# A change to a kernel

A Trainium2 kernel in raw Bass. Each change is traced through the code before it is run; then its result is given, and at the end why.

## The inputs

From the reference program:

~~~python
kernel_name = 'mk_adaln_d1_jaxref_r8_700f6c'
~~~

The reference program's inputs, by name, type and shape:

~~~text
L0_attn_hidden_states: float32 [4, 1024, 128]
L0_attn_Wqkv: float32 [384, 128]
L0_attn_bqkv: float32 [384]
L0_attn_Wd: float32 [128, 128]
L0_attn_bd: float32 [128]
L0_ffn_Wq: float32 [512, 128]
L0_ffn_keys: float32 [4, 128, 2, 64]
L0_ffn_down_embed: float32 [2048, 128]
L0_ffn_up_embed: float32 [2048, 128]
L0_ffn_Wg: float32 [512, 128]
L0_ffn_Wu: float32 [512, 128]
L0_ffn_Wd: float32 [128, 512]
L0_c: float32 [4, 128]
L0_wmod: float32 [128, 768]
~~~

## The kernel

This version passes the check below. Parts that the changes do not touch are left out, as marked.

~~~python
import concourse.bass as bass
from concourse import mybir
from contextlib import ExitStack
F32 = mybir.dt.float32
BF16 = mybir.dt.bfloat16
U32 = mybir.dt.uint32
ALU = mybir.AluOpType
ACT = mybir.ActivationFunctionType
AX = mybir.AxisListType
B, S, D = 4, 1024, 128
P = 128
NI = S // P
H, HD = 16, 8
G2 = H // 2
SCALE = HD ** -0.5
EPS = 1e-5
INTER, RH, NKEY, NEXP, TOPK = 512, 4, 128, 2048, 8
HALF = 64
NB = 32
NC = P // NB
KR = 48
NCH = NEXP // NKEY
# ... lines 23 to 28 left out
C_ID, C_MASK, C_BONES = 0, P, 2 * P
# ... lines 30 to 35 left out
def constants():
# ... lines 37 to 41 left out
    hh, d, g2 = row // 64, row // 8 % 8, row % 8
    c[row, C_BONES + 2 * g2 + hh] = 1.0
# ... lines 44 to 51 left out
def adaln_block(nc, x, wqkv, bqkv, wd, bd, wq, keys, down, up, wg, wu, wd2, cc, wmod, cst_in, out):
    ctx = ExitStack()
    with ctx:
        def sb(name, shape, dt=F32, at=ctx):
            return at.enter_context(nc.sbuf_tensor(name, shape, dt))
# ... lines 57 to 60 left out
        qs_d = dram("qs_d", [B, 2, KR, G2, S], BF16)
        ks_d = dram("ks_d", [B, 2, KR, G2, S], BF16)
        ed_d = dram("ed_d", [4, P, G2, 2, P], F32)
        dT_d = dram("dT_d", [P, NCH, D], F32)
# ... lines 65 to 69 left out
        onesb = sb("onesb", [1, P], BF16)
        ones1 = sb("ones1", [1, P])
        a_all = sb("a_all", [P, B, NI, H, HD + 1])
        ident = cst[:, C_ID:C_ID + P]
        pb = [ctx.enter_context(nc.psum_tensor(f"pb{i}", [P, 1024], F32)) for i in range(4)]
        names = (
            "w_first", "w_in", "c_ready", "wt_ps", "wt_sb", "silu_c", "scb", "mod_ps", "mod_sb", "setup_dve", "bias_ps", "bcol_sb",
# ... lines 77 to 90 stand in the diff
            ins.then_inc(own, 1)
            eng.wait_ge(own, count[0])
        def run(parts):
            for _ in parts:
                pass
        def wait_alone(eng, what, value, passed):
            eng.wait_ge(s[what], value)
            eng.sem_inc(s[passed], 1)
        att = ExitStack()
        kall = sb("kall", [P, B, G2, S], BF16, at=att)
# ... lines 101 to 106 stand in the diff
        xin = sb("xin", [P, B, NI, D], at=prep)
        stage = sb("stage", [P, 5, S], at=prep)
        wnat = stage[:, :, :].rearrange("p f (t d) -> p (f t) d", d=D)
        wrow = sb("wrow", [1, 3 * D], at=prep)
        brow = sb("brow", [1, 4, P], at=prep)
        wvp = sb("wvp", [1, 3, 4, D], BF16, at=prep)
        onesk = sb("onesk", [2, S], BF16, at=prep)
# ... lines 114 to 128 left out
        dT = sb("dT", [P, NCH, D], at=over)
        over.close()
        qkp = sb("qkp", [P, 2, 3, S], BF16, at=prep)
        prep.close()
        qm = sb("qm", [P, 2, 2, G2, P], BF16, at=att)
        ed = sb("ed", [P, 4, G2, 2, P], at=att)
        et = sb("et", [P, 2, 8, P], at=att)
        mraw = sb("mraw", [P, 2, 2, G2, 2], at=att)
        mfin = sb("mfin", [P, G2, 2], at=att)
        esub = sb("esub", [P, 2, 2, H], at=att)
        es = sb("es", [P, 2, 2, H], at=att)
        rts = sb("rts", [P, 4, P], at=att)
        rsb = sb("rsb", [P, 2, 2, H, HD + 1], at=att)
        rdn = sb("rdn", [P, 2, 2 * H], at=att)
        rdb = sb("rdb", [P, NB], at=att)
        rn = sb("rn", [P, 2, 2, H, HD], at=att)
        rr = sb("rr", [P, 2, H, HD], at=att)
        xb = cst[:, C_COS:C_COS + 2 * NB * NB].rearrange("p (e j i) -> p e j i", e=2, j=NB)
        zb = sb("zb", [P, 2, NB, NB], at=att)
        tb = sb("tb", [P, NB, NB], at=att)
        vt = sb("vt", [P, 2 * H, NB], at=att)
        att.close()
# ... lines 151 to 182 left out
        iotac = sb("iotac", [P, NCH, P // NT], BF16, at=ffn)
        grid = sb("grid", [P, B * RH * TOPK * TOPK], at=ffn)
        down_s = sb("down_s", [P, NCH, D], at=ffn)
        up_s = sb("up_s", [P, NCH, D], at=ffn)
        hotx = sb("hotx", [P, NT, NCH, P // NT], BF16, at=ffn)
        r4 = sb("r4", [P, 3, 2, NT, NCH, P // NT], BF16, at=ffn)
        hoty = sb("hoty", [P, 2, NT, NKEY], BF16, at=ffn)
        su = sb("su", [P, NCH, B, P], at=ffn)
# ... lines 191 to 206 left out
        for s_ in range(STEPS):
# ... lines 208 to 216 left out
        def chunk(s_, bb, n):
            return chunk_list.index((s_, bb, n))
        def slot(s_, bb, n):
            return chunk_at.index(chunk(s_, bb, n))
# ... lines 221 to 223 left out
        def blocks(i, n):
            res = []
            for k in range(4):
                for hh in range(2):
                    g2, j = (4 * n + k, i) if n < 2 else (4 * (n % 2) + k, (n - 2) // 2)
                    res.append((hh * 4 + k, g2, hh, j))
            return res
        def max_units(s_):
            i = block_of(s_)
            res = []
            for c0 in range(0, (i + 1) * P, 512):
# ... lines 235 to 237 left out
                res += [(g0, together, c0, w) for g0 in range(0, G2, together)]
# ... lines 239 to 242 left out
        for s_ in range(STEPS):
# ... lines 244 to 260 left out
        for s_ in range(STEPS):
            i = block_of(s_)
            for bb in range(2):
# ... lines 264 to 270 left out
                for at, n in mine:
                    ends = (at, n) == mine[-1]
                    sums_at[at].append((s_, bb, n, ends))
                    if n >= 2:
                        used_by.append(("r_done", 2 * s_ + bb + 1) if ends else ("av_done", 1 + sum(1 for u in used_by if u[0] == "av_done")))
# ... lines 276 to 288 left out
        def bank_free(eng, kind, which):
            at = turn_of[kind, which] - 2
            if at >= 0:
                if turns[at][0] == "e":
                    eng.wait_ge(s["exp_done"], turns[at][1] + 1)
# ... lines 294 to 298 left out
        at = 0
# ... lines 300 to 327 left out
        pick = ident.rearrange("p (q n) -> p q n", q=4)[:, :, 0:HD + 1]
        q_ld = ("q_ld0", "q_ld1")
        x_ld = ("x_ld0", "x_ld1")
        parts_st = (("q_st0", "q_st1"), ("k_st0", "k_st1"))
        ka_ld = ("ka_ld0", "ka_ld1")
        ed_st = ("ed_st0", "ed_st1")
        def edn(s_, bb):
            return 2 * (s_ % 2) + bb
        def spread_w(q):
            return pb[2][:, (q % 2) * 512:(q % 2) * 512 + 512].rearrange("p (j c g) -> p j c g", g=P // NT, c=NCH)
# ... lines 338 to 344 left out
        def _(sp):
            def ld(dst, src, group="w_in"):
                sp.dma_start(dst, src).then_inc(s[group], 16)
# ... lines 348 to 364 left out
            ld(wnat[:, 24:24 + NCH, :], down.rearrange("(c p) d -> p c d", p=P))
# ... lines 366 to 368 left out
            sp.wait_ge(s["c_ready"], 2)
            for hh in range(2):
                sp.dma_start(kall[64 * hh + KR:64 * hh + KR + 2, :, :, :].rearrange("p b g n -> p (b g) n"),
                             onesk[:, :].unsqueeze(1).broadcast_to([2, B * G2, S])).then_inc(s["k1_ld"], 16)
            sp.wait_ge(s["wt_sb"], (24 + NCH) // 4)
            sp.dma_start(dT_d, dT[:, :, :]).then_inc(s["dT_st"], 16)
            def load_qa(s_):
                i = block_of(s_)
                for bb in range(2):
                    for hh in range(2):
                        sp.dma_start(qa[64 * hh:64 * hh + KR, s_ % 2, bb, :, :], qs_d[batch(s_, bb), hh, :, :, i * P:(i + 1) * P]).then_inc(s[q_ld[s_ % 2]], 16)
            def load_pair(pr):
                sp.wait_ge(s[parts_st[0][pr]], 16 * 24)
                load_qa(pr)
                sp.wait_ge(s[parts_st[1][pr]], 16 * 24)
                for bb in range(2):
                    b = batch(pr, bb)
                    for hh in range(2):
                        sp.dma_start(kall[64 * hh:64 * hh + KR, b, :, 0:P], ks_d[b, hh, :, :, 0:P]).then_inc(s[ka_ld[pr]], 16)
            for b in range(B):
                for qk, dst, order in ((0, qs_d, (0, 0, 1, 1, 0, 2)), (1, ks_d, (0, 1, 0, 1, 2, 0))):
                    sp.wait_ge(s["parts"], 2 * b + qk + 1)
                    for hh in range(2):
                        for r, part in enumerate(order):
                            sp.dma_start(dst[b, hh, r * HD:(r + 1) * HD, :, :].rearrange("d g s -> (d g) s"),
                                         qkp[64 * hh:64 * hh + 64, qk, part, :]).then_inc(s[parts_st[qk][b // 2]], 16)
                    if (b, qk) == (2, 0):
                        sp.wait_ge(s["c_ready"], 5)
                        load_pair(0)
            load_pair(1)
            for b in range(B):
                for hh in range(2):
                    sp.dma_start(kall[64 * hh:64 * hh + KR, b, :, P:S], ks_d[b, hh, :, :, P:S]).then_inc(s["kb_ld"], 16)
            for s_ in range(STEPS):
                if s_ + 2 < STEPS:
# ... lines 404 to 410 stand in the diff
                for bb in range(2):
                    sp.wait_ge(s[ed_st[bb]], 16 * (s_ + 1))
                    for c in range(NC):
                        sp.dma_start(xb[c * NB + bb * H:c * NB + (bb + 1) * H, s_ % 2, :, :],
                                     ed_d[edn(s_, bb), c * NB:(c + 1) * NB, :, :, c * NB:(c + 1) * NB].rearrange("j g e i -> (g e) j i")
                                     ).then_inc(s[x_ld[s_ % 2]], 16)
            sp.wait_ge(s["e_lg"], CHUNKS)
            for b in range(B):
                sp.dma_start(xs[:, b, 0:1, :], x[b, 0:P].rearrange("(i p) d -> p i d", p=P)).then_inc(s["xa_ld"], 16)
            sp.wait_ge(s["dT_st"], 16)
            sp.dma_start(down_s[:, :, :], dT_d).then_inc(s["tab_ld"], 16)
            sp.dma_start(up_s[:, :, :], up.rearrange("(c p) d -> p c d", p=P)).then_inc(s["tab_ld"], 16)
            for b in range(B):
                sp.dma_start(xs[:, b, 1:NI, :], x[b, P:S].rearrange("(i p) d -> p i d", p=P)).then_inc(s["xr_ld"], 16)
            for i in range(NI):
                sp.wait_ge(s["out_ready"], i + 1)
                sp.dma_start(out[:, i * P:(i + 1) * P, :].rearrange("b p d -> p b d"), xs[:, :, i, :]).then_inc(s["out_st"], 16)
            sp.wait_ge(s["out_st"], 16 * NI)
        @block.gpsimd
        def _(g):
            nc.gpsimd.memset(ones1[:, :], 1.0).then_inc(s["c_ready"], 1)
            nc.gpsimd.memset(onesk[:, :], 1.0).then_inc(s["c_ready"], 1)
# ... lines 433 to 439 stand in the diff
            def clear_inverse(ss):
                if ss >= 2:
# ... lines 442 to 452 stand in the diff
                g.wait_ge(s[x_ld[par]], 16 * 2 * NC * (ss // 2 + 1))
                nc.gpsimd.tensor_tensor(xb[:, par, :, :], xb[:, par, :, :], rdb[:, :].unsqueeze(1).broadcast_to([P, NB, NB]), ALU.mult).then_inc(s["xb_ready"], 1)
            def right_side(ss):
                i, pr, par = block_of(ss), ss % 2, ss % 2
                to = rn[:, par, :, :, :]
                g.wait_ge(s["es_ready"], ss + 1)
                if ss >= 2:
                    g.wait_ge(s["px_done"], 4 * (ss - 1))
                lk(nc.gpsimd.tensor_tensor(to, a_all[:, 2 * pr:2 * pr + 2, i, :, 0:HD], es[:, par, :, :].unsqueeze(3).broadcast_to([P, 2, H, HD]), ALU.mult))
                g.wait_ge(s["r_evac"], 2 * ss + 2)
                lk(nc.gpsimd.tensor_tensor(to, to, rsb[:, par, :, :, 0:HD], ALU.add))
# ... lines 464 to 471 stand in the diff
        @block.scalar
        def _(a):
            a.wait_ge(s["w_first"], 16 * setup_in["w_first"])
            nc.scalar.activation(sc[:, :], cT[:, :], ACT.Silu).then_inc(s["silu_c"], 1)
            def weights_turned(n):
                a.wait_ge(s["wt_ps"], n + 1)
                to = wT[:, 4 * n:4 * n + 4, :] if n < 6 else dT[:, 4 * n - 24:4 * n - 20, :]
                nc.scalar.activation(to, pb[n % 4][:, 0:512].rearrange("p (t d) -> p t d", d=D), ACT.Copy).then_inc(s["wt_sb"], 1)
# ... lines 480 to 497 left out
            for n in range(1, (24 + NCH) // 4):
# ... lines 499 to 508 left out
            def exponents(k):
                s_, bb, n = chunk_list[k]
                a.wait_ge(s["e_lg"], k + 1)
                src = turn_bank("e", k)[:, :].rearrange("p (e k i) -> p e k i", e=2, k=4)
                if n < 2:
                    if n == 0 and s_ >= 2:
                        a.wait_ge(s["acc_done"], 3 * (s_ - 1))
                    dst = ed[:, edn(s_, bb), 4 * n:4 * n + 4, :, :].rearrange("p k e i -> p e k i")
# ... lines 517 to 521 left out
                nc.scalar.activation(dst, src, ACT.Exp, scale=SCALE).then_inc(s["exp_done"], 1)
# ... lines 523 to 554 left out
            def turn_normed(i):
                a.wait_ge(s["var2"], i + 1)
                nc.scalar.activation(sd2[:, :], rs2[:, :], ACT.Sqrt).then_inc(s["sd2"], 1)
                a.wait_ge(s["h2T_ps"], i + 1)
                nc.scalar.activation(h2T[:, :, :].rearrange("p b n -> p (b n)"), pb[0][:, 0:512], ACT.Copy).then_inc(s["h2T_sb"], 1)
            def gates(i, cs=range(4)):
                for c in cs:
                    a.wait_ge(s["gu_ps"], 4 * i + c + 1)
                    if c >= 2:
                        a.wait_ge(s["act"], 4 * i + c - 1)
                    nc.scalar.activation(sg[:, c % 2, :], pair(c)[:, 0:512], ACT.Silu).then_inc(s["sg"], 1)
            def queries(i):
# ... lines 567 to 583 stand in the diff
                if g_ in first:
                    diagonal_weights(first.index(g_))
                if chunk_at[g_] is not None:
                    exponents(chunk_at[g_])
                sums_out(g_)
                rows_solved(g_)
                sums_back(g_)
            sums_out(LAST)
            rows_solved(LAST)
            sums_back(LAST + 1)
            turn_attention(0)
            turn_normed(0)
            gates(0, (0, 1))
            solved(STEPS - 1, 0)
            gates(0, (2, 3))
            queries(0)
# ... lines 600 to 606 stand in the diff
                if i + 1 < NI:
# ... lines 608 to 615 stand in the diff
        def _(pe):
            mm = nc.tensor.matmul
            pe.wait_ge(s["w_first"], 16 * setup_in["w_first"])
            def turn_weights(n):
                for t in range(4):
                    last = mm(pb[n % 4][:, t * P:(t + 1) * P], wnat[:, 4 * n + t, :], ident, start=True, stop=True)
                last.then_inc(s["wt_ps"], 1)
# ... lines 623 to 625 left out
            for b in range(B):
                mm(pb[b][:, 0:512], scb[:, b, :], wm[:, 0:512], start=True, stop=True)
                mm(pb[b][:, 512:768], scb[:, b, :], wm[:, 512:768], start=True, stop=True).then_inc(s["mod_ps"], 1)
            pe.wait_ge(s["w_in"], 16 * setup_in["w_in"])
            for n in range(1, (24 + NCH) // 4):
# ... lines 631 to 637 left out
            pe.wait_ge(s["wt_sb"], (24 + NCH) // 4)
            for n in range(4):
                last = mm(pb[3][:, n:n + 1], brow[0:1, n, :], ones1[0:1, 0:1], start=True, stop=True)
            last.then_inc(s["bias_ps"], 1)
            def turn(b):
# ... lines 643 to 645 left out
                for t in range(NI):
                    last = mm(pb[0][:, t * P:(t + 1) * P], hn[:, t, :], ident, start=True, stop=True)
                last.then_inc(s["hT_ps"], 1)
            def project(b, qk):
                if qk == 0:
                    pe.wait_ge(s["hT_sb"], b + 1)
                if b or qk:
                    pe.wait_ge(s["rope"], 2 * (2 * b + qk))
                for w in range(2):
                    for half in range(2):
                        last = mm(pb[1 + w][:, half * 512:(half + 1) * 512], wp[:, 2 * qk + w, :], hT[:, half * 512:(half + 1) * 512], start=True, stop=True)
                last.then_inc(s["proj"], 1)
            def values(b):
# ... lines 659 to 662 left out
                for half in range(2):
                    for part in range(3):
                        mm(pb[3][:, half * 512:(half + 1) * 512], onesb[0:1, :], wvp[0:1, part, :, :].rearrange("a t d -> a (t d)"), start=part == 0, stop=False, skip_group_check=True)
                for t in range(NI):
                    last = mm(pb[3][:, t * P:(t + 1) * P], hT[:, t * P:(t + 1) * P], wT[:, 2, :], start=False, stop=True, skip_group_check=True)
                last.then_inc(s["v_ps"], 1)
            def diagonal_logits(b):
# ... lines 670 to 672 left out
                for t in range(NI):
                    last = mm(pb[0][:, t * H:(t + 1) * H], prod[:, t * P:(t + 1) * P], cst[:, C_BONES:C_BONES + H], start=True, stop=True)
# ... lines 675 to 686 left out
            def max_job(k):
                kind, s_, bb, u = jobs[k]
                i, par = block_of(s_), s_ % 2
# ... lines 690 to 694 left out
                if kind == "turn":
                    pe.wait_ge(s["mx_ready"], turns_of[k] + 1)
                    for g2 in range(G2):
                        last = mm(pb[0][:, g2 * P:(g2 + 1) * P], mx[:, g2, :], identb[:, :], start=True, stop=True)
                    last.then_inc(s["mT_done"], 1)
                    return
                if u == 0 and bb == 0:
                    pe.wait_ge(s[q_ld[par]], 64 * (s_ // 2 + 1))
                    if s_ == 0:
                        pe.wait_ge(s["k1_ld"], 32)
                    if s_ < 2:
                        pe.wait_ge(s[ka_ld[s_]], 16 * 4)
                    if s_ == 2:
                        pe.wait_ge(s["kb_ld"], 16 * 2 * B)
                g0, count, c0, w = max_units(s_)[u]
                last_block = c0 + w == (i + 1) * P
                for m in range(count):
                    for hh in range(2):
                        place = pb[0][:, hh * 512 + m * w:hh * 512 + (m + 1) * w]
                        last = mm(place, qa[64 * hh:64 * hh + KR, par, bb, g0 + m, :], kall[64 * hh:64 * hh + KR, batch(s_, bb), g0 + m, c0:c0 + w],
                                  start=True, stop=not last_block, skip_group_check=True)
                if last_block:
                    for m in range(count):
                        for hh in range(2):
                            last = mm(pb[0][:, hh * 512 + (m + 1) * w - P:hh * 512 + (m + 1) * w], identb[:, :], maskb[:, :], start=False, stop=True, skip_group_check=True)
                last.then_inc(s["max_lg"], 1)
            def scores(which):
                s_, bb, n = chunk_list[which]
                i, par = block_of(s_), s_ % 2
                if n == 0 or n == 2:
                    pe.wait_ge(s["qm_ready"], 2 * s_ + bb + 1)
                bank_free(pe, "e", which)
# ... lines 727 to 733 stand in the diff
                    pe.wait_ge(s["rT_sb"], 2 * s_ + bb + 1)
                    bank_free(pe, "r", 2 * s_ + bb)
                    to = turn_bank("r", 2 * s_ + bb)[:, 0:H * (HD + 1)].rearrange("p (g q d) -> p g q d", g=4, q=4)
                    for g4 in range(4):
                        last = mm(to[:, g4], rts[:, g4, :], pick, start=True, stop=True)
                    last.then_inc(s["rn_ps"], 1)
            started = set()
# ... lines 741 to 750 stand in the diff
                        pe.wait_ge(s["acur"], 8 * (s_ - 1))
                    for k, g2, hh, j in blocks(i, n):
                        h = 2 * g2 + hh
                        q = h % 4
                        if n < 2:
                            lhs, rhs = cst[:, C_DZ:C_DZ + HD + 1], ed[:, edn(s_, bb), g2, hh, :]
                        else:
                            lhs, rhs = a_all[:, batch(s_, bb), j, h, :], et[:, off(s_, bb, n) % 2, k, :]
                        last = mm(rT[32 * q:32 * q + HD + 1, h // 4, :], lhs, rhs, start=(s_, bb, q) not in started, stop=True, skip_group_check=True)
# ... lines 760 to 762 left out
                    elif n >= 2:
                        last.then_inc(s["av_done"], 1)
            def multiply_inverse(ss, c):
                rows = slice(c * NB, (c + 1) * NB)
                if c == 0:
                    pe.wait_ge(s["z_ready"], ss + 1)
                    wait_alone(pe, "rn_ready", ss + 1, "passed_pe")
                    if ss:
                        pe.wait_ge(s["acur"], 8 * ss)
                else:
                    wait_alone(pe, "rr_ready", 3 * ss + c, "passed_pe")
                for bb in range(2):
                    for h in range(H):
                        right = rr[rows, bb, h, :] if c else rn[rows, ss % 2, bb, h, :]
                        last = mm(px[tile_of(c, h % 2), bb, h, :], vt[rows, bb * H + h, :], right, start=True, stop=True, skip_group_check=True)
                last.then_inc(s["px_done"], 1)
            def add_known(ss, c):
                i = block_of(ss)
                done, to = slice(0, c * NB), slice(c * NB, (c + 1) * NB)
                wait_alone(pe, "acur", 8 * ss + 2 * c, "passed_pe")
                for bb in range(2):
                    for h in range(H):
                        last = mm(pacc[tile_of(c, h % 2), bb, h, :], ed[done, edn(ss, bb), h // 2, h % 2, to], a_all[done, batch(ss, bb), i, h, 0:HD],
                                  start=True, stop=True, skip_group_check=True)
# ... lines 787 to 793 left out
            def attention_out(i):
                pe.wait_ge(s["ac_ready"], i + 1)
                if i:
                    pe.wait_ge(s["su_sb"], NCH * i)
                for t in range(B):
                    last = mm(pb[0][:, t * P:(t + 1) * P], ac[:, t, :], ident, start=True, stop=True)
                last.then_inc(s["at_ps"], 1)
                pe.wait_ge(s["at_sb"], i + 1)
                for t in range(B):
                    mm(pb[0][:, 512 + t * P:512 + (t + 1) * P], aT[:, t, :], wT[:, 3, :], start=True, stop=False)
                    for part in range(3):
                        last = mm(pb[0][:, 512 + t * P:512 + (t + 1) * P], onesb[0:1, :], bdp[0:1, part, :], start=False, stop=part == 2)
                last.then_inc(s["y_ps"], 1)
            def turn_normed(i):
                pe.wait_ge(s["h2_ready"], i + 1)
                for t in range(B):
                    last = mm(pb[0][:, t * P:(t + 1) * P], h2[:, t, :], ident, start=True, stop=True)
                last.then_inc(s["h2T_ps"], 1)
            hx = h2T[:, :, :].rearrange("p b n -> p (b n)")
            def gates(i, cs=range(4)):
                pe.wait_ge(s["h2T_sb"], i + 1)
                for c in cs:
                    if c >= 2:
                        pe.wait_ge(s["act"], 4 * i + c - 1)
                    mm(pair(c)[:, 0:512], wT[:, 8 + c, :], hx, start=True, stop=True)
                    mm(pair(c)[:, 512:1024], wT[:, 12 + c, :], hx, start=True, stop=True).then_inc(s["gu_ps"], 1)
            def queries(i):
                pe.wait_ge(s["act"], 4 * i + 4)
                for c in range(4):
                    if c >= 2:
                        pe.wait_ge(s["q_sb"], 4 * i + c - 1)
                    mm(pb[0][:, (c % 2) * 512:(c % 2) * 512 + 512], wT[:, 4 + c, :], hx, start=True, stop=True).then_inc(s["q_ps"], 1)
            def similarities(i):
                pe.wait_ge(s["q_sb"], 4 * i + 4)
                for t in range(B):
                    if t >= 2:
                        pe.wait_ge(s["sim_red"], 4 * i + t - 1)
                    for q in range(2):
                        for h in range(RH):
                            c, e = 2 * q + h // 2, h % 2
                            last = mm(pair(t)[:, e * 512 + c * P:e * 512 + (c + 1) * P], qT[64 * e:64 * e + 64, c, t, :],
                                      wT[64 * e:64 * e + 64, 20 + c, :], start=True, stop=True)
                    last.then_inc(s["sim_ps"], 1)
                    yield
            def dense_half(i):
                if i >= 2:
                    pe.wait_ge(s["out_ready"], i - 1)
                for t in range(B):
                    for c in range(4):
                        mm(acc(i)[:, t, :], hid[:, c, t, :], wT[:, 16 + c, :], start=t == 0 and c == 0, stop=True, skip_group_check=True)
            def expert_gates(i):
                pe.wait_ge(s["sim_red"], 4 * i + 4)
                for c in range(NCH):
                    if c >= 2:
                        pe.wait_ge(s["su_sb"], NCH * i + c - 1)
                    mm(pb[0][:, (c % 2) * 512:(c % 2) * 512 + 512], down_s[:, c, :], hx, start=True, stop=True).then_inc(s["su_ps"], 1)
            def spread(i, t):
                n = B * i + t
                pe.wait_ge(s["r_ready"], 3 * (n + 1))
                pe.wait_ge(s["hot_y"], n + 1)
                for k in range(QT):
                    q = QT * n + k
                    if q >= 2:
                        pe.wait_ge(s["g_ready"], q - 1)
                    for j in range(NT // QT):
                        at = k * (NT // QT) + j
                        for part in range(3):
                            last = mm(spread_w(q)[:, j].rearrange("p c g -> p (c g)"), hoty[:, n % 2, at, :],
                                      r4[:, part, n % 2, at, :, :].rearrange("p c g -> p (c g)"), start=part == 0, stop=part == 2, skip_group_check=True)
                    last.then_inc(s["w_ps"], 1)
                    yield
            def expert_sum(i, t):
                pe.wait_ge(s["g_ready"], QT * (B * i + t + 1))
                for c in range(NCH):
                    if c == NCH // 2:
                        yield
# ... lines 870 to 875 stand in the diff
                        next(others, None)
                run(others)
            for k in prologue:
                max_job(k)
            for g_ in range(LAST):
                if chunk_at[g_] is not None:
                    scores(chunk_at[g_])
# ... lines 883 to 893 left out
            turn_normed(0)
            pe.wait_ge(s["exp_done"], CHUNKS)
# ... lines 896 to 910 left out
            run(alike)
            pe.wait_ge(s["rT_sb"], 2 * STEPS)
            dense_half(0)
            multiply_inverse(STEPS - 1, 3)
            pe.wait_ge(s["tab_ld"], 32)
            expert_gates(0)
            attention_out(1)
# ... lines 918 to 926 stand in the diff
                if more:
                    queries(i + 1)
                    alike = similarities(i + 1)
                    next(alike)
                    next(alike)
                between(spread(i, 3), expert_sum(i, 2))
                if more:
                    run(alike)
                    dense_half(i + 1)
                run(expert_sum(i, 3))
                if more:
                    expert_gates(i + 1)
# ... lines 939 to 941 left out
        def _(v):
# ... lines 943 to 949 left out
            def after(ins):
                ins.then_inc(s["dve"], 1)
                n[0] += 1
            def settled():
                v.wait_ge(s["dve"], n[0])
            def statistics(b):
                for t in range(NI):
                    after(V.bn_stats(st[:, t, :], xin[:, b, t, :]))
                settled()
                for t in range(NI):
                    after(V.bn_aggr(mv[:, t, :], st[:, t, :]))
                settled()
                V.tensor_scalar(rs[:, :], mv[:, :, 1], EPS, None, ALU.add).then_inc(s["var_ready"], 1)
            def normalise(b):
# ... lines 964 to 967 left out
                for t in range(NI):
                    after(V.tensor_scalar(hn[:, t, :], xin[:, b, t, :], mv[:, t, 0:1], rs[:, t:t + 1], ALU.subtract, ALU.mult))
                settled()
                lk(V.tensor_tensor(hn[:, :, :], hn[:, :, :], mod[:, b, 1:2, :].broadcast_to([P, NI, D]), ALU.mult))
                V.tensor_tensor(hn[:, :, :], hn[:, :, :], mod[:, b, 0:1, :].broadcast_to([P, NI, D]), ALU.add).then_inc(s["h_ready"], 1)
            v.wait_ge(s["w_first"], 16 * setup_in["w_first"])
            after(V.memset(onesb[:, :], 1.0))
            v.wait_ge(s["silu_c"], 1)
            V.tensor_copy(scb[:, :, :], sc[:, :].unsqueeze(2).broadcast_to([P, B, P])).then_inc(s["scb"], 1)
            statistics(0)
            v.wait_ge(s["wt_sb"], 1)
            for qk in range(2):
                src = wT[:, qk, :].rearrange("p (g e d) -> p e d g", g=G2, e=2)
                bsrc = wrow[0:1, qk * D:(qk + 1) * D].rearrange("p (g e d) -> p e d g", g=G2, e=2)
                for w in range(2):
                    dst = wp[:, 2 * qk + w, :].rearrange("p (e d g) -> p e d g", e=2, g=G2)
                    bdst = brow[0:1, 2 * qk + w, :].rearrange("p (e d g) -> p e d g", e=2, g=G2)
                    for dd, ss in ((dst, src), (bdst, bsrc)):
                        for e in range(2):
                            if w == 0:
                                after(V.tensor_copy(dd[:, e], ss[:, e]))
                            else:
                                after(V.tensor_copy(dd[:, e, 2:8], ss[:, e, 2:8]))
                                after(V.tensor_copy(dd[:, e, 0], ss[:, e, 1]))
                                after(V.tensor_copy(dd[:, e, 1], ss[:, e, 0]))
            settled()
            vrow = (wrow[0:1, 2 * D:3 * D], wrow[0:1, 0:D])
            for part in range(3):
                after(V.tensor_copy(wvp[:, part, :, :], vrow[part % 2].unsqueeze(1).broadcast_to([1, 4, D])))
                lk(V.tensor_copy(bdp[:, part, :], bdrow[:, part % 2, :]))
                if part < 2:
                    after(V.tensor_tensor(vrow[(part + 1) % 2], vrow[part % 2], wvp[:, part, 0, :], ALU.subtract))
                    lk(V.tensor_tensor(bdrow[:, (part + 1) % 2, :], bdrow[:, part % 2, :], bdp[:, part, :], ALU.subtract))
            v.sem_inc(s["setup_dve"], 1)
            v.wait_ge(s["mod_sb"], B)
            for m in (1, 4):
                after(V.tensor_scalar(mod[:, :, m, :], mod[:, :, m, :], 1.0, None, ALU.add))
# ... lines 1005 to 1010 stand in the diff
                lk(V.tensor_tensor(tmpm[:, :, :], tmpm[:, :, :], mod[:, :, m, :], ALU.max))
                lk(V.tensor_scalar(mod[:, :, m, :], mod[:, :, m, :], 0.0, 2.0, ALU.is_ge, ALU.mult))
                lk(V.tensor_scalar(mod[:, :, m, :], mod[:, :, m, :], -1.0, None, ALU.add))
                lk(V.tensor_tensor(mod[:, :, m, :], mod[:, :, m, :], tmpm[:, :, :], ALU.mult))
            v.wait_ge(s["bias_ps"], 1)
            lk(V.tensor_copy(bcol[:, :], pb[3][:, 0:4]))
# ... lines 1017 to 1020 left out
            for b in range(B):
# ... lines 1022 to 1024 left out
                for qk, res in ((0, qf), (1, kf)):
                    v.wait_ge(s["proj"], 2 * b + qk + 1)
                    V.scalar_tensor_tensor(t1[:, :], pb[1][:, :], bcol[:, 2 * qk:2 * qk + 1], cst[:, C_COS:C_COS + S], ALU.add, ALU.mult).then_inc(s["rope"], 1)
                    V.scalar_tensor_tensor(t2[:, :], pb[2][:, :], bcol[:, 2 * qk + 1:2 * qk + 2], cst[:, C_SIN:C_SIN + S], ALU.add, ALU.mult).then_inc(s["rope"], 1)
                    v.wait_ge(s["rope"], 2 * (2 * b + qk + 1))
                    lk(V.tensor_tensor(res[:, :], t1[:, :], t2[:, :], ALU.add))
                    if b:
                        v.wait_ge(s[parts_st[qk][(b - 1) // 2]], 16 * 12 * (1 + (b - 1) % 2))
                    lk(V.tensor_copy(qkp[:, qk, 0, :], res[:, :]))
                    lk(V.tensor_tensor(t1[:, :], res[:, :], qkp[:, qk, 0, :], ALU.subtract))
                    lk(V.tensor_copy(qkp[:, qk, 1, :], t1[:, :]))
                    V.tensor_tensor(qkp[:, qk, 2, :], t1[:, :], qkp[:, qk, 1, :], ALU.subtract).then_inc(s["parts"], 1)
                    v.wait_ge(s["parts"], 2 * b + qk + 1)
# ... lines 1038 to 1046 left out
            def max_job(k, meanwhile):
                kind, s_, bb, u = jobs[k]
                i, par = block_of(s_), s_ % 2
                if kind == "turn":
                    run(meanwhile)
                    v.wait_ge(s["mT_done"], turns_of[k] + 1)
                    V.tensor_tensor(qm[:, par, bb, :, :].rearrange("p g n -> p (g n)"), qa[:, par, bb, :, :].rearrange("p g n -> p (g n)"), pb[0][:, :],
# ... lines 1054 to 1072 left out
                lk(V.tensor_scalar(mrow[:, :, :, KR], mf, -1.0, None, ALU.mult))
                lk(V.scalar_tensor_tensor(mrow[:, :, :, KR + 1], mf, -1.0, mrow[:, :, :, KR], ALU.mult, ALU.subtract))
                eb = esub[:, par, bb, :].rearrange("p (g e) -> p g e", e=2)
# ... lines 1076 to 1078 left out
                lk(V.tensor_tensor(eb, lb, mrow[:, :, :, KR], ALU.add))
                V.tensor_tensor(eb, eb, mrow[:, :, :, KR + 1], ALU.add).then_inc(s["mx_ready"], 1)
            def begin_inverse(ss):
                par = ss % 2
# ... lines 1083 to 1087 left out
                lk(V.reciprocal(rdn[:, par, :].rearrange("p (b h) -> p b h", b=2), rsb[:, par, :, :, HD]))
                v.sem_inc(s["rd_ready"], 1)
                lk(V.transpose(rdb[:, :], rdn[:, par, :]))
                v.wait_ge(s["dve"], n[0])
                v.sem_inc(s["rdb_ready"], 1)
            def inverse(ss):
                par = ss % 2
                v.wait_ge(s["zb_ready"], ss + 1)
                v.wait_ge(s["xb_ready"], ss + 1)
                for j in range(NB - 1):
                    w, u = NB - 1 - j, j + 1
                    v.wait_ge(s["dve"], n[0])
                    V.tensor_tensor(tb[:, 0:u, 0:w], xb[:, par, j:j + 1, u:].broadcast_to([P, u, w]),
                                    zb[:, par, 0:u, j:j + 1].broadcast_to([P, u, w]), ALU.mult).then_inc(s["dve"], 1)
                    n[0] += 1
                    yield
                    v.wait_ge(s["dve"], n[0])
                    V.tensor_tensor(zb[:, par, 0:u, u:], zb[:, par, 0:u, u:], tb[:, 0:u, 0:w], ALU.add).then_inc(s["dve"], 1)
                    n[0] += 1
                    yield
# ... lines 1108 to 1112 left out
            def next_rows(ss, c):
                par = ss % 2
                rows = slice(c * NB, (c + 1) * NB)
                v.wait_ge(s["acc_done"], 3 * ss + c)
                for e in range(2):
                    lk(V.tensor_tensor(parity(rr[rows, :, :, :], e), parity(pacc[tile_of(c, e), :, :, :], e),
                                       rdn[rows, par, :].rearrange("p (b g e) -> p b g e", b=2, e=2)[:, :, :, e].unsqueeze(3).broadcast_to([NB, 2, G2, HD]), ALU.mult))
                V.tensor_tensor(rr[rows, :, :, :], rr[rows, :, :, :], rn[rows, par, :, :, :], ALU.add).then_inc(s["rr_ready"], 1)
# ... lines 1121 to 1148 left out
            def best_keys(i):
                for t in range(B):
                    wait_alone(v, "sim_ps", 4 * i + t + 1, "passed_dve")
# ... lines 1152 to 1156 left out
                    yield
# ... lines 1158 to 1163 left out
                    yield
                v.wait_ge(s["sim_red"], 4 * i + 4)
            def selection(i):
                TH = B * RH
                svx = sv[:, 0].rearrange("p t h k -> p (t h) k").unsqueeze(3).broadcast_to([P, TH, TOPK, TOPK])
                svy = sv[:, 1].rearrange("p t h k -> p (t h) k").unsqueeze(2).broadcast_to([P, TH, TOPK, TOPK])
# ... lines 1170 to 1181 left out
                V.tensor_tensor(wsub[:, :, :], scs[:, :, :], scs[:, :, 0:1].broadcast_to([P, TH, TOPK]), ALU.subtract).then_inc(s["sub_ready"], 1)
                yield
# ... lines 1184 to 1187 left out
                for q in range(2):
                    lk(V.tensor_tensor(picked[:, :, :], pabf[:, q:q + 1, :].broadcast_to([P, TOPK, TH * TOPK]), iotap[:, :, :], ALU.is_equal))
# ... lines 1190 to 1194 left out
                    yield
                lk(V.tensor_scalar(lastk[:, :], sel[:, 0, :], NCH - 0.5, float(NKEY - 1), ALU.is_ge, ALU.mult))
                lk(V.tensor_tensor(sel[:, 1, :], sel[:, 1, :], lastk[:, :], ALU.max))
                lk(V.tensor_scalar(sel[:, 0, :], sel[:, 0, :], float(NCH - 1), None, ALU.min))
# ... lines 1199 to 1201 left out
                lk(V.tensor_tensor(sel[:, 2, :].rearrange("p (m k) -> p m k", k=TOPK), wex[:, :, :],
                                   wrs[:, :].unsqueeze(2).broadcast_to([P, TH, TOPK]), ALU.mult))
# ... lines 1204 to 1208 left out
                lk(V.scalar_tensor_tensor(ix4[:, :, :], selT[:, 0, :].unsqueeze(2).broadcast_to(over_g), 1.0,
                                          cst[:, C_GRP:C_GRP + P // NT].unsqueeze(1).broadcast_to(over_g), ALU.add, ALU.mult))
                lk(V.tensor_copy(iy4[:, :, :], selT[:, 1, :].unsqueeze(2).broadcast_to([P, B * NT, 4])))
                lk(V.tensor_copy(w4[:, 0, :, :], selT[:, 2, :].unsqueeze(2).broadcast_to(over_g)))
                lk(V.tensor_tensor(wrest[:, 0, :], selT[:, 2, :], w4[:, 0, :, 0], ALU.subtract))
                lk(V.tensor_copy(w4[:, 1, :, :], wrest[:, 0, :].unsqueeze(2).broadcast_to(over_g)))
                lk(V.tensor_tensor(wrest[:, 1, :], wrest[:, 0, :], w4[:, 1, :, 0], ALU.subtract))
                lk(V.tensor_copy(w4[:, 2, :, :], wrest[:, 1, :].unsqueeze(2).broadcast_to(over_g)))
            def one_hots(i, t):
                m = B * i + t
                mine = slice(t * NT, (t + 1) * NT)
                shape = [P, NT, NCH, P // NT]
# ... lines 1221 to 1224 left out
                lk(V.tensor_tensor(hotx[:, :, :, :], ix4[:, mine, :].unsqueeze(2).broadcast_to(shape),
                                   iotac[:, :, :].unsqueeze(1).broadcast_to(shape), ALU.is_equal))
                yield
                keys = [P, NT, NKEY // 4, 4]
                V.tensor_tensor(hoty[:, m % 2, :, :].rearrange("p j (k e) -> p j k e", e=4), iy4[:, mine, :].unsqueeze(2).broadcast_to(keys),
                                iotab[:, :].rearrange("p (k e) -> p k e", e=4).unsqueeze(1).broadcast_to(keys), ALU.is_equal).then_inc(s["hot_y"], 1)
                yield
                for part in range(3):
                    V.tensor_tensor(r4[:, part, m % 2, :, :, :], hotx[:, :, :, :], w4[:, part, mine, :].unsqueeze(2).broadcast_to(shape), ALU.mult).then_inc(s["r_ready"], 1)
                    yield
            def weigh(i, t):
                if t == 0:
                    v.wait_ge(s["su_sb"], NCH * (i + 1))
                for k in range(QT):
# ... lines 1239 to 1242 left out
                    yield
            def between(quarters, others, each=1):
                for _ in quarters:
                    for _ in range(each):
                        next(others, None)
                run(others)
# ... lines 1249 to 1256 left out
            for g_ in range(LAST):
                def some(g_=g_):
                    if g_ in begin_at:
                        begin_inverse(begin_at[g_])
                    if g_ in inv_at:
                        ss, count = inv_at[g_]
                        for _ in range(count):
                            next(work[ss])
                            yield
# ... lines 1266 to 1296 left out
            lk(V.tensor_copy(iotap[:, :, :], cst[:, C_IOTA:C_IOTA + TOPK].unsqueeze(2).broadcast_to([P, TOPK, B * RH * TOPK])))
            run(selection(0))
# ... lines 1299 to 1301 left out
            lk(V.tensor_scalar(iotac[:, :, :], cst[:, C_IOTA:C_IOTA + NCH].unsqueeze(2).broadcast_to([P, NCH, P // NT]), 1.0, None, ALU.add))
            for i in range(NI):
                more = i + 1 < NI
                restart()
                run(one_hots(i, 0))
                if more:
                    attention_out(i + 1)
                between(weigh(i, 0), one_hots(i, 1))
                if more:
                    normed(i + 1)
                between(weigh(i, 1), one_hots(i, 2))
                if more:
                    gates(i + 1)
                between(weigh(i, 2), one_hots(i, 3))
                between(weigh(i, 3), best_keys(i + 1) if more else iter(()))
                if more:
                    rest = selection(i + 1)
                    next(rest)
                finish(i)
                if more:
                    run(rest)
def kernel(**inputs):
    import numpy as np
    import concourse.bacc as _bacc
    from concourse.bass_utils import run_bass_kernel_spmd as _run
# ... lines 1327 to 1336 left out
~~~

## The check

Each version is built for the chip and then run in the instruction-level simulator with its race detector on. The run must end, and the outputs must be finite and agree with the reference within bounds. A version can fail by a data race, a semaphore race, a deadlock, NaN or inf, wrong values, a read of memory that it has not written, or a refusal by the build. The simulator fills memory that was never written with NaN and refuses most reads of bytes that still belong to an earlier tile. The race detector takes semaphore waits and drains, with what follows from them, as order. Queue order serves between TensorE's matmuls and transposes, except in the row-tile case below; on another engine it does not order a compute instruction's write after an earlier compute instruction's read, whatever the distance. It also counts as data races, when nothing orders them, two engines on one PSUM bank and 32-partition quadrant, reads included; two matmuls from different row tiles of one tiling mode into one bank and quadrant; and two Pool instructions in which different Q7 cores both read or both write the same 16 partitions, the cores being counted from each operand's start partition. A wait on an engine's compute instruction covers its earlier compute instructions. Most reads of SBUF or PSUM bytes last written under another tensor's name are refused, padding included.

## Change 1, to the kernel above

~~~diff
--- before.py
+++ after.py
@@ -77,14 +77,14 @@
             "h_ready", "hT_ps", "hT_sb", "var_ready", "sd_ready", "proj", "rope", "parts", "q_st0", "q_st1", "k_st0", "k_st1", "prod_ready",
             "ld_ps", "ld_sb", "v_ps", "v_sb", "dT_st",
             "k1_ld", "ka_ld0", "ka_ld1", "kb_ld", "q_ld0", "q_ld1", "max_lg", "max_red", "mx_ready", "mT_done", "qm_ready", "es_ready",
-            "e_lg", "exp_done", "av_done", "ed_masked", "ed_st0", "ed_st1", "x_ld0", "x_ld1",
+            "e_lg", "exp_done", "av_done", "ed_st0", "ed_st1", "x_ld0", "x_ld1",
             "r_done", "rT_sb", "rn_ps", "r_evac",
             "rd_ready", "rdb_ready", "xb_ready", "zb_ready", "pool_link", "rn_ready", "z_ready", "px_done", "acur", "acc_done", "rr_ready",
             "xa_ld", "xr_ld", "tab_ld",
             "ac_ready", "at_ps", "at_sb", "y_ps", "h2_ready", "var2", "sd2", "h2T_ps", "h2T_sb", "gu_ps", "sg", "act",
             "mlp_ps", "q_ps", "q_sb", "sim_ps", "sim_red", "sub_ready", "ex_ready", "ivf_ready", "ivr_ready",
             "hot_y", "r_ready", "w_ps", "g_ready", "su_ps", "su_sb", "acc_ps", "out_ready", "out_st",
-            "dve", "passed_dve", "passed_pe", "passed_pool")
+            "dve", "passed_dve", "passed_pe")
         s = {n: sem(n) for n in names}
         def link(eng, ins, own, count):
             count[0] += 1
@@ -101,6 +101,7 @@
         ldg = sb("ldg", [P, B, NI, H], at=att)
         identb = sb("identb", [P, P], BF16, at=att)
         maskb = sb("maskb", [P, P], BF16, at=att)
+        ident4 = sb("ident4", [P, 4 * P], BF16, at=att)
         mx = sb("mx", [P, G2, P], BF16, at=att)
         qa = sb("qa", [P, 2, 2, G2, P], BF16, at=att)
         prep = ExitStack()
@@ -404,7 +405,7 @@
                     sp.wait_ge(s["qm_ready"], 2 * s_ + 2)
                     load_qa(s_ + 2)
                 for bb in range(2):
-                    sp.wait_ge(s["ed_masked"], 2 * s_ + bb + 1)
+                    sp.wait_ge(s["exp_done"], chunk(s_, bb, 1) + 1)
                     sp.dma_start(ed_d[edn(s_, bb)], ed[:, edn(s_, bb), :, :, :]).then_inc(s[ed_st[bb]], 16)
                 if s_ >= 2:
                     sp.wait_ge(s["z_ready"], s_ - 1)
@@ -433,7 +434,6 @@
             nc.gpsimd.memset(a_all[:, :, :, :, :], 1.0).then_inc(s["c_ready"], 1)
             nc.gpsimd.memset(mx[:, :, :], 0.0).then_inc(s["c_ready"], 1)
             nc.gpsimd.memset(qa[:, :, :, :, :], 0.0).then_inc(s["c_ready"], 1)
-            zero = g.to_reg(0.0)
             n = [0]
             def lk(ins):
                 link(g, ins, s["pool_link"], n)
@@ -442,11 +442,6 @@
                     g.wait_ge(s["z_ready"], ss - 1)
                 lk(nc.gpsimd.memset(zb[:, ss % 2, :, :], 0.0))
                 nc.gpsimd.memset(zb[:, ss % 2, :, :].rearrange("p k i -> p (k i)")[:, 0:NB * NB:NB + 1], 1.0).then_inc(s["zb_ready"], 1)
-            def mask(s_, bb):
-                wait_alone(g, "exp_done", chunk(s_, bb, 1) + 1, "passed_pool")
-                block_ed = ed[:, edn(s_, bb), :, :, :]
-                nc.gpsimd.affine_select(out=block_ed, in_=block_ed, compare_op=ALU.is_ge, fill=zero, base=0,
-                                        pattern=[[0, G2], [0, 2], [1, P]], channel_multiplier=-1).then_inc(s["ed_masked"], 1)
             def scaled(ss):
                 par = ss % 2
                 g.wait_ge(s["rdb_ready"], ss + 1)
@@ -464,8 +459,8 @@
                 g.wait_ge(s["rd_ready"], ss + 1)
                 nc.gpsimd.tensor_tensor(to, to, rdn[:, par, :].rearrange("p (b h) -> p b h", b=2).unsqueeze(3).broadcast_to([P, 2, H, HD]), ALU.mult).then_inc(s["rn_ready"], 1)
             for s_ in range(STEPS):
-                mask(s_, 0)
-                mask(s_, 1)
+                if s_ == 0:
+                    g.wait_ge(s["exp_done"], 1)
                 clear_inverse(s_)
                 scaled(s_)
                 right_side(s_)
@@ -567,17 +562,18 @@
                 for c in range(4):
                     a.wait_ge(s["q_ps"], 4 * i + c + 1)
                     nc.scalar.activation(qT[:, c, :, :].rearrange("p b n -> p (b n)"), pb[0][:, (c % 2) * 512:(c % 2) * 512 + 512], ACT.Copy).then_inc(s["q_sb"], 1)
-            def selection(i):
+            def indices_spread(i):
                 a.wait_ge(s["ivf_ready"], i + 1)
                 for q in range(2):
                     nc.scalar.activation(ivr[:, q, :, :].rearrange("p a (m k) -> p a m k", k=TOPK),
                                          ivf[:, q].rearrange("p m a -> p a m").unsqueeze(3).broadcast_to([P, TOPK, B * RH, TOPK]), ACT.Copy).then_inc(s["ivr_ready"], 1)
+            def exponentials(i):
                 a.wait_ge(s["sub_ready"], i + 1)
                 nc.scalar.activation(wex[:, :, :], wsub[:, :, :], ACT.Exp).then_inc(s["ex_ready"], 1)
-            def expert_gates(i):
+            def expert_gates(i, cs=range(NCH)):
                 if i:
                     a.wait_ge(s["acc_ps"], i)
-                for c in range(NCH):
+                for c in cs:
                     a.wait_ge(s["su_ps"], NCH * i + c + 1)
                     nc.scalar.activation(su[:, c, :, :].rearrange("p b n -> p (b n)"), pb[0][:, (c % 2) * 512:(c % 2) * 512 + 512], ACT.Silu).then_inc(s["su_sb"], 1)
             for g_ in range(LAST):
@@ -600,7 +596,8 @@
             solved(STEPS - 1, 1)
             solved(STEPS - 1, 2)
             solved(STEPS - 1, 3)
-            selection(0)
+            indices_spread(0)
+            exponentials(0)
             expert_gates(0)
             turn_attention(1)
             for i in range(NI):
@@ -608,8 +605,10 @@
                     turn_normed(i + 1)
                     gates(i + 1)
                     queries(i + 1)
-                    expert_gates(i + 1)
-                    selection(i + 1)
+                    indices_spread(i + 1)
+                    expert_gates(i + 1, range(4))
+                    exponentials(i + 1)
+                    expert_gates(i + 1, range(4, NCH))
                 if i + 2 < NI:
                     turn_attention(i + 2)
         @block.tensor
@@ -727,7 +726,10 @@
                 to = turn_bank("e", which)
                 for k, g2, hh, j in blocks(i, n):
                     last = mm(to[:, k * P:(k + 1) * P], kall[64 * hh:64 * hh + KR + 2, batch(s_, bb), g2, j * P:(j + 1) * P],
-                              qm[64 * hh:64 * hh + KR + 2, par, bb, g2, :], start=True, stop=True)
+                              qm[64 * hh:64 * hh + KR + 2, par, bb, g2, :], start=True, stop=n >= 2, skip_group_check=True)
+                if n < 2:
+                    for hh in range(2):
+                        last = mm(to[:, hh * 512:(hh + 1) * 512], maskb[:, :], ident4[:, :], start=False, stop=True, skip_group_check=True)
                 last.then_inc(s["e_lg"], 1)
             def sums_back(g_):
                 for s_, bb in back_at[g_]:
@@ -741,10 +743,7 @@
             def weighted_sums(g_):
                 for s_, bb, n, ends in sums_at[g_]:
                     i = block_of(s_)
-                    if n < 2:
-                        pe.wait_ge(s["ed_masked"], 2 * s_ + bb + 1)
-                    else:
-                        pe.wait_ge(s["exp_done"], chunk(s_, bb, n) + 1)
+                    pe.wait_ge(s["exp_done"], chunk(s_, bb, n) + 1)
                     if (s_, bb, 0) not in started and (s_ or bb):
                         pe.wait_ge(s["rT_sb"], 2 * s_ + bb)
                     if n == 2 * i and i and bb == 0:
@@ -870,6 +869,11 @@
                     last = mm(acc(i)[:, t, :], su[:, c, t, :], up_s[:, c, :], start=False, stop=True, skip_group_check=True)
                 if t == B - 1:
                     last.then_inc(s["acc_ps"], 1)
+            def normed_and_sum(i, more):
+                if more:
+                    turn_normed(i + 1)
+                    yield
+                yield from expert_sum(i, 0)
             def between(quarters, others):
                 for k, _ in enumerate(quarters):
                     if k % 2:
@@ -918,9 +922,7 @@
             for i in range(NI):
                 more = i + 1 < NI
                 run(spread(i, 0))
-                if more:
-                    turn_normed(i + 1)
-                between(spread(i, 1), expert_sum(i, 0))
+                between(spread(i, 1), normed_and_sum(i, more))
                 if more:
                     gates(i + 1)
                 between(spread(i, 2), expert_sum(i, 1))
@@ -1005,6 +1007,7 @@
             settled()
             normalise(0)
             after(V.tensor_copy(identb[:, :], ident))
+            after(V.tensor_copy(ident4[:, :].rearrange("p (k n) -> p k n", k=4), ident.unsqueeze(1).broadcast_to([P, 4, P])))
             after(V.tensor_copy(maskb[:, :], cst[:, C_MASK:C_MASK + P]))
             for m in (2, 5):
                 lk(V.tensor_scalar(tmpm[:, :, :], mod[:, :, m, :], -1.0, 0.25, ALU.mult, ALU.max))
~~~

### Trace

1. The diff, hunk by hunk.
   - Names: `ed_masked` and `passed_pool` leave the semaphore list.
   - `ident4`, [P, 512] BF16, is added in `att`, 1024 bytes per partition.
   - SP: the `ed_d` store waits on `exp_done` instead of `ed_masked`.
   - Pool: the register `zero`, the function `mask` and its calls go. One wait on `exp_done` >= 1 stays for step 0.
   - ACT: `selection` is split into `indices_spread` and `exponentials`. `expert_gates` takes a range `cs`.
   - PE `scores`: `stop=n >= 2`, then for n < 2 two matmuls of `maskb` against `ident4` with `start=False`.
   - PE `weighted_sums`: it waits on `exp_done` for every n.
   - PE tail: `turn_normed(i + 1)` moves into `spread(i, 1)` through `normed_and_sum`.
   - DVE: `ident4` is filled from `ident`, four copies.

2. Is the added mask the right way round? A matmul gives lhsT.T @ rhs, so `mm(to, maskb, ident4)` gives out[key j, column q] = maskb[q % 128, j]. `max_job` uses `identb` against `maskb`, which gives maskb[query, key]. In `scores` partitions are keys and columns are queries, so the transposed form is the needed one. The removed select kept i - p >= 0, that is query >= key, which is the same triangle. The orientation holds.

3. Operand legality. The stationary operand is [128, 128] bf16, the moving operand [128, 512] bf16, the output 512 fp32, one bank. `to` is a 1024-column fp32 tensor of two banks, and hh picks bank 0 or bank 1. All within the Trainium skill's PSUM page. `ident4` is written by DVE through `after(...)`, directly before the `maskb` copy. The `lk` calls on `tmpm` that follow wait on counts of the same engine, and later DVE increments that PE consumes come after them (`proj` evacuation, `qm_ready`). So `ident4` is written before its first read.

4. Do the mask matmuls add to the logits? Run chunk n = 0 of step 0 (i = 0). `blocks(0, 0)` loops k outside, hh inside, and yields places 0, 4, 1, 5, 2, 6, 3, 7. Bank 0 of `to` receives places 0, 1, 2, 3 (columns 0-127, 128-255, 256-383, 384-511). Bank 1 receives places 4 to 7. Each is issued with `start=True` on all 128 output partitions, so on all four quadrants.

5. By the Trainium skill's PSUM page, a first matmul clears the written-bits of the whole 2 KiB bank on the quadrants it writes, then sets bits only for its own columns. Bank 0 by hand:
   - place 0: bits set on 0-127.
   - place 1: bank cleared, bits set on 128-255 only.
   - place 2: bits on 256-383 only.
   - place 3: bits on 384-511 only.
   Data of places 0, 1, 2 stays, with clear bits. Then `mm(to[:, 0:512], maskb, ident4, start=False)` covers all 512 columns. On 384-511 the bit is set and the mask is added. On 0-383 the bit is clear, so the mask overwrites the logits. Bank 1 behaves alike: only place 7 keeps its logits.

6. Does the rest of the kernel agree that the clear is bank-wide? `dense_half` uses `start=t == 0 and c == 0` for four token blocks of one bank, and `weighted_sums` starts once per (s_, bb, q), with q choosing a quadrant. Both rely on one start clearing all columns of the bank. `attention_out` finishes each t group before the next start, which is safe. `skip_group_check=True` on the new matmuls takes away a check of groups.

7. `max_job` has a similar form: starts for m in `range(count)`, then masks with `start=False`. Does it show that the form works? With count above 1 the earlier m blocks would also be overwritten there. That result, however, is only a row shift subtracted from both diagonal and other exponents, so a wrong shift cancels in the ratio. The definition of `together` is left out. In `scores` the value is the logit itself and does not cancel.

8. Effect. `exponents` reads `to` with `ACT.Exp, scale=SCALE`. For overwritten places an unmasked entry holds the mask's allowed value, presumably 0, and gives 1; a masked entry gives about 0. So for k = 0, 1, 2 of each chunk, six of eight heads, `ed` holds a triangle of ones instead of exp of the shifted scores. `weighted_sums` (rhs `ed`), the `ed_d` store feeding `xb`, and `add_known` all use it. The same happens in a middle step, i = 4, and in the last, since n < 2 always denotes the diagonal block. Everything stays finite, as ones over positive denominators are ordinary numbers.

9. Remaining waits. SP waits `exp_done` >= `chunk(s_, bb, 1) + 1`. ACT increments in chunk order, so the wait covers chunk 1 and, when listed earlier, chunk 0. `weighted_sums` waits on its own chunk. The reuse of `ed` still waits `acc_done` >= 3 * (s_ - 1), which comes after `z_ready`, `xb_ready` and `x_ld` of the earlier step, so after its store.

10. Pool: `exp_done` >= 1 now stands before the memset of `zb`, whose bytes may overlap `prep` tensors. PE issues its prologue after the setup work, so the first exponent comes late. Which `prep` tensor lies under `zb` is partly in left-out lines, so this stays open, with no fault shown.

11. ACT tail: `exponentials(i + 1)` now follows four `su` evacuations. PE's `expert_gates(i + 1)` follows `expert_sum(i, 3)`, which needs only `weigh(i, 3)` on DVE. DVE reaches the `sub_ready` increment before `finish(i)`. No cycle appears. `su_sb` counts stay in the order of c.

12. PE tail: `turn_normed(i + 1)` waits `h2_ready` after the second quarter of `spread(i, 1)`. That quarter needs `g_ready` up to the end of `weigh(i, 0)`, and DVE then does `normed(i + 1)` before `weigh(i, 1)`. The chain is forward only.

13. Forecast. The overwrite of three of every four diagonal score blocks happens on every schedule and raises no error. Step 10 is only an unproven possibility. The run should end with finite outputs that differ from the reference.

Verdict before the run: it gives wrong values (chance of passing: 7 in 100).

### Result

The version failed with a data race.

~~~text
RaceCondition: Single-core race (core 0)
WRITE(zb) without proper synchronization with prior op READ(qkp) that updates q_st1 to 272, but this WRITE only waited on q_st1 >= 192. The prior op is SDMA packets on HWDGE queue of SP (qSPDynamicHW) engines 0,1,2,3,4,5,6,7,8,9,10,11,12,13,14,15 (#107 on engine 0).
Prior Instruction I-172 :  SP DMACopy out=[dt.bfloat16@qs_d_set+2621440:[[1024, 64], [1, 1024]]] in=[dt.bfloat16@qkp_set:[[6144, 64], [1, 1024]]] queue=qSPDynamicHW mode=Copy oob_is_err=True cce_op=AluOpType.bypass single_packet=False ant_dge_precooked=False  update:S[q_st1]+=16
Current Instruction I-556 :  PL Memset wait:S[exp_done]>=1 out=[dt.float32@zb_set:[[2048, 128], [1, 1024]]] mode=Const constant=0  update:S[pool_link]++1
~~~

## Trying a fix

SP's store I-172 reads `qkp` and brings `q_st1` to 272, the fifth store of batch 3 after batch 2's 192. Pool's I-556, the first `zb` memset, shares its bytes, but its chain knows only `q_st1` >= 192, DVE's wait for b = 3. The change replaced the waits of both `mask` calls by `exp_done` >= 1, which may precede the rest of batch 3. Restoring `exp_done` >= `chunk(0, 1, 1) + 1` also serves any other old reader there; that order likely comes through step 1's loads. A second fault is hidden: step 5's bank-wide clears leave one of four diagonal blocks accumulating. Only the first block per bank may start, places 0 and 4. `max_job` has the same form, mended with m == 0.

~~~diff
--- before.py
+++ after.py
@@ -461,5 +461,5 @@
             for s_ in range(STEPS):
                 if s_ == 0:
-                    g.wait_ge(s["exp_done"], 1)
+                    g.wait_ge(s["exp_done"], chunk(0, 1, 1) + 1)
                 clear_inverse(s_)
                 scaled(s_)
@@ -712,5 +712,5 @@
                         place = pb[0][:, hh * 512 + m * w:hh * 512 + (m + 1) * w]
                         last = mm(place, qa[64 * hh:64 * hh + KR, par, bb, g0 + m, :], kall[64 * hh:64 * hh + KR, batch(s_, bb), g0 + m, c0:c0 + w],
-                                  start=True, stop=not last_block, skip_group_check=True)
+                                  start=m == 0, stop=not last_block, skip_group_check=True)
                 if last_block:
                     for m in range(count):
@@ -727,5 +727,5 @@
                 for k, g2, hh, j in blocks(i, n):
                     last = mm(to[:, k * P:(k + 1) * P], kall[64 * hh:64 * hh + KR + 2, batch(s_, bb), g2, j * P:(j + 1) * P],
-                              qm[64 * hh:64 * hh + KR + 2, par, bb, g2, :], start=True, stop=n >= 2, skip_group_check=True)
+                              qm[64 * hh:64 * hh + KR + 2, par, bb, g2, :], start=k % 4 == 0, stop=n >= 2, skip_group_check=True)
                 if n < 2:
                     for hh in range(2):
~~~

The kernel before the change passed with the same count awaited ahead of this memset, so the `qkp` reads should be ordered again and no new cycle arises. With one start per bank, later blocks overwrite where bits are clear, and the mask then adds everywhere. Row tiles hh = 0 and 1 keep separate banks. Remaining risks are left-out schedule lines, the shift by `ident4`, and an order in later steps that `ed_masked` used to give. Chance of passing: 77 in 100.

The patched version passed the check.

The run confirms the three edits together; the patched version was not run on a chip. The restored count cures the race. That its order comes through step 1's loads is the try's guess at left-out lines; the pass shows only that the order is there for the bytes under `zb`. Neither `start=k % 4 == 0` nor `start=m == 0` was run alone, so no run shows that either is needed. The form in `max_job` was already in the kernel that passed before the change, so it is no fault of the change.

## Why change 1 failed

The deciding rule is the check's: a compute instruction's write into reused bytes must be ordered after every earlier read of them, here by SP's stores of `qkp`, by waits or drains and what follows from them. The Trainium skill's DMA page agrees that only the full completion count shows a DMA finished. Before the change `mask(0, 0)` and `mask(0, 1)` gave that order on Pool. On a chip the memset could zero query parts before they are stored (not run).

The trace in hindsight. Step 10 went wrong. It had the right place, "whose bytes may overlap `prep` tensors", but rested on "the first exponent comes late" and left the rest open. That is timing, not order, and it considered compute, not SP's stores. The printed `sp.dma_start(..., qkp[64 * hh:64 * hh + 64, qk, part, :])` is a late reader of a `prep` tensor, and `load_pair(0)` is issued before batch 3's stores. Step 13 then set step 10 aside and forecast a run that ends with finite outputs, where the check stopped on the race.

Step 1 said the wait "stays"; the diff adds it. Step 9 listed the remaining waits without asking what else the removed `mask` waits ordered.

The written-bits fault of steps 5 to 8 follows from the skill's PSUM page, but the race was reported first, and its wrong values were never run. The patched version does not have it: it starts once per bank, in `scores` and in `max_job`.

To carry over. When a change removes a block with its semaphore waits, list every later access that was ordered through them, on that engine or on another, and the writes into reused memory among these. For each, find a wait, a chain of waits or, for compute instructions, an explicit drain that reaches the end of the earlier accesses to those bytes, for a DMA its full completion count. That an access runs late is not an order.
